# A change to a kernel

A Trainium2 kernel in raw Bass. Each change is traced through the code before it is run; then its result is given, and at the end why.

## The inputs

From the reference program:

~~~python
kernel_name = 'mk_cond_resid_d4_seqx_r2_0bb943'
~~~

The reference program's inputs, by name, type and shape:

~~~text
x: float32 [8, 512, 512]
fside_BxSxS_0: float32 [8, 512, 512]
itok_B_18_1004: int32 [8]
itok_B_0_5: int32 [8]
itok_B_0_8: int32 [8]
itok_B_0_3: int32 [8]
L0_cond_Wq: float32 [512, 512]
L0_cond_bq: float32 [512]
L0_cond_Wk: float32 [512, 512]
L0_cond_bk: float32 [512]
L0_cond_Wv: float32 [512, 512]
L0_cond_bv: float32 [512]
L0_cond_Wo: float32 [512, 512]
L0_cond_bo: float32 [512]
L0_cond_b_prev: float32 [1, 1, 512]
L0_cond_b_self: float32 [1, 1, 512]
L1_cond_braak_embed: float32 [6, 512]
L2_cond_W1: float32 [10, 512, 128]
L2_cond_b1: float32 [10, 128]
L2_cond_W2: float32 [10, 128, 512]
L2_cond_b2: float32 [10, 512]
L2_cond_gamma: float32 [10, 512]
L2_cond_beta: float32 [10, 512]
L3_cond_lora_A: float32 [4, 16, 512]
L3_cond_lora_B: float32 [4, 512, 16]
L3_cond_lang_embed: float32 [4, 512]
~~~

## The kernel

This version passes the check below. Parts that the changes do not touch are left out, as marked.

~~~python
from contextlib import ExitStack
import concourse.bass as bass
from concourse import mybir
F32 = mybir.dt.float32
F16 = mybir.dt.float16
I32 = mybir.dt.int32
ALU = mybir.AluOpType
ACT = mybir.ActivationFunctionType
AX_X = mybir.AxisListType.X
B, S, D = 8, 512, 512
H, DH = 16, 32
P = 128
NT = S // P
ND = D // P
NG, NJ = H // 4, 4
NSTEP = NG * NT
STAGES, LANGS, A, RLANGS, RANK = 6, 10, 128, 4, 16
SCALE = 1.0 / float(DH) ** 0.5
# ... lines 19 to 25 left out
DMAS_PER_STACK = 3 * NJ * 16
LOW_ROW = 32
LR = 32
NROWS = LOW_ROW + H
def order_mid(tail, head):
    adapters = []
# ... lines 32 to 42 stand in the diff
        return [("PART", n, step) for n in range(PARTS - 1)] + [step]
    slots = [("IN", NT), ("IN", NT + 1), ("PART", 0, ("K", 0)), ("IN", NT + 2), ("PART", 1, ("K", 0)),
             ("IN", NT + 3), ("K", 0)] + parts(("Q", 0)) + parts(("KS", 0))
    for g in range(1, NG):
        slots += parts(("K", g)) + parts(("Q", g)) + parts(("KS", g))
    for kind in ("VS", "V"):
        for n in range(NG):
            slots += parts((kind, n))
# ... lines 51 to 56 stand in the diff
        out += later.get(i, [])
        if maxima and i >= opens[maxima[0][1]]:
            out.append(maxima.pop(0))
        elif not maxima and not rows:
            out.append(("MROW",))
            rows = True
            late = i + PARTS
        if adapters:
            out += [a for a in (adapters.pop(0),) if a]
        if rows and not sums and i >= late and not adapters:
# ... lines 67 to 87 stand in the diff
    def give(bank, step):
        uses[bank].append(step)
    n = m = 0
    for step in order_mid(False, True):
        if step[0] == "IN":
            give((1, 3)[step[1] % 2], step)
        elif step[0] in ("Q", "K", "KS", "VS", "V"):
# ... lines 95 to 99 left out
        elif step[0] in ("MROW", "SROW"):
            give({"MROW": 4, "SROW": 6}[step[0]], step)
    for g in range(NG):
        give(3, ("SELF", g))
# ... lines 104 to 112 left out
    ring = {"X1T": (0, 1), "P1T": (0, 1), "S1": (2, 3), "PV1": (4, 6), "NIN": NIN_BANKS}
    for t in range(NT):
        give((4, 6)[t // 2], ("WO", t))
    for step in ORDER_L1:
        if step[0] in ring:
            give(ring[step[0]][step[1] % len(ring[step[0]])], step)
    for step in order_mid(True, False):
        if step[0] not in ("NORM", "SCALE", "SQ"):
            give(2, step)
    where = {step: (k, c) for k, steps in uses.items() for c, step in enumerate(steps)}
    return where, {k: len(steps) for k, steps in uses.items()}
WHERE, USES = plan_banks()
# ... lines 125 to 132 stand in the diff
               ("X3T", 1), ("SQ", 2), ("ADP", 3), ("LOW", 1), ("SQ", 3)] + norm[2]
            + [("LORA", 0), ("LORA", 1), ("SCALE", 2), ("X3T", 2), ("SCALE", 3), ("LOW", 2), ("X3T", 3),
               ("LORA", 2), ("LOW", 3), ("LORA", 3)])
def plan_last():
    order = [step for step in order_last() if step in WHERE and step[0] != "WO"]
    skip = [step for step in WHERE if step in order or step[0] == "NIN"]
    count = {k: (B - 1) * USES[k] + BEFORE[k] + min([WHERE[step][1] for step in skip if WHERE[step][0] == k]
                                                  + [USES[k]]) for k in USES}
    where = {}
    for step in order:
        k = ADAPTER_BANKS[step[1]] if step in ADAPTER_STEPS else WHERE[step][0]
        where[step] = (k, count[k])
        count[k] += 1
    return where
ADAPTER_STEPS = set(order_mid(True, False))
BEFORE = {k: NIN_BANKS.count(k) + (k == 2) for k in USES}
LAST = plan_last()
def build_program(nc, x, f, len_, stage_, lang_, rlang_, Wq, bq, Wk, bk, Wv, bv, Wo, bo, b_prev, b_self,
                  embed, W1, b1, W2, b2, gamma, beta, lora_A, lora_B, lang_embed, out):
    ctx = ExitStack()
    with ctx:
        def sb(name, shape, dt=F32):
            return ctx.enter_context(nc.sbuf_tensor(name, shape, dt))
        def sem(name):
            return ctx.enter_context(nc.semaphore(name))
# ... lines 158 to 163 stand in the diff
        bias_k = sb("bias_k", [P, NG])
        bias_ks = sb("bias_ks", [P, NG])
        bo_rows = sb("bo_rows", [P, D])
        head_cols = sb("head_cols", [P, NG, H])
        head_rows = sb("head_rows", [NROWS, NG, P], F16)
        tiles_in = sb("tiles_in", [P, NT, D])
        xT = sb("xT", [P, 2, ND, S], F16)
        fT = sb("fT", [P, 2, ND, S], F16)
        f16 = sb("f16", [P, 2, NT, D], F16)
        qk32 = sb("qk32", [P, 3, S])
        half = sb("half", [P, 2, 4, S], F16)
        prod = sb("prod", [P, S])
        KQ = sb("KQ", [P, NJ, NG, 2, S], F16)
        V = sb("V", [P, NT, D])
        vsT = sb("vsT", [P, NG, S])
        nmx = sb("nmx", [P, NT, H])
        esum = sb("esum", [P, NT, H])
        self2 = sb("self2", [H, 2, S])
        norms16 = sb("norms16", [NROWS, 2, S], F16)
        shift = sb("shift", [H, S], F16)
        big = sb("big", [P, 2, NJ, S])
        t1 = sb("t1", [P, S])
        t2 = sb("t2", [P, S])
        x1 = sb("x1", [P, NT, D])
        ecol = sb("ecol", [P, NT + ND * LR])
        q1 = sb("q1", [P, 2, D])
        q1T = sb("q1T", [P, 2, 2, ND, P], F16)
        p1_both = sb("p1_both", [P, 2, 2, S])
        nmax = sb("nmax", [P, 2])
        rsum = sb("rsum", [P, 2])
        rrec = sb("rrec", [P, NT])
# ... lines 195 to 214 left out
        p1T = p1_both[:, 1].bitcast(F16).rearrange("p a (h k n) -> p a h k n", h=2, k=NT)
# ... lines 216 to 223 left out
        mask16 = half[0:B, 0, 0, :]
        mask_dram = nc.dram_tensor("mask_rows", (B, S), F16, kind="Internal").ap()
# ... lines 226 to 230 left out
            if isinstance(b, int) and b == B - 1 and step in LAST:
                return LAST[step]
            k, c = WHERE[step]
            return k, b * USES[k] + (BEFORE[k] + c)
# ... lines 235 to 240 stand in the diff
        def wait_full(eng, step, b):
            k, c = place(step, b)
            eng.wait_ge(full[k], c + 1)
        def wait_read(eng, step, b):
            k, c = place(step, b)
            eng.wait_ge(free[k], c + 1)
        def done(step, b=0):
            return full[place(step, b)[0]]
        def read(step, b=0):
            return free[place(step, b)[0]]
# ... lines 251 to 255 left out
        consts = sem("consts")
# ... lines 257 to 267 left out
        mask_out = sem("mask_out")
        tile_in = [sem(f"tile_in{n}") for n in range(NT)]
        in_hi = sem("in_hi")
        f_hi = sem("f_hi")
        f_lo = sem("f_lo")
        qk_hi = sem("qk_hi")
        qk_lo = sem("qk_lo")
        stacked = [sem(f"stacked{g}") for g in range(NG)]
# ... lines 276 to 296 left out
        q1_done = sem("q1_done")
# ... lines 298 to 301 left out
        rec1 = sem("rec1")
# ... lines 303 to 320 left out
        def hi_lo(eng, out_ap, left, right, first=True, last=True, part=None):
            pairs = [(l[lh], r[rh]) for l, r in zip(left, right) for lh, rh in ((0, 0), (1, 0), (0, 1))]
            each = len(pairs) // PARTS
            at = range(len(pairs)) if part is None else range(part * each, (part + 1) * each)
            for n in at:
                mm = eng.matmul(out_ap, pairs[n][0], pairs[n][1], start=(first and n == 0),
                                stop=(last and n == len(pairs) - 1))
            return mm
        @block.gpsimd
        def _(eng):
            eng.memset(ident[:, :], 0.0).then_inc(consts, 1)
# ... lines 332 to 337 stand in the diff
                for g in range(NG):
                    v = head_rows32[:, g, :].rearrange("h (j d) -> h j d", j=NJ)
                    eng.wait_ge(sel_ready, 1 + NG * n + g)
                    eng.affine_select(out=v, in_=v, compare_op=ALU.not_equal, fill=1.0 / RS, base=-g - low,
                                      pattern=[[-NG, NJ], [0, DH]], channel_multiplier=1).then_inc(sel_ready, 1)
            eng.wait_ge(sel_ready, 1 + 2 * NG)
            eng.iota(kpos, pattern=[[1, S]], base=0, channel_multiplier=0,
                     allow_small_or_imprecise_dtypes=True).then_inc(sel_ready, 1)
            eng.wait_ge(sel_ready, 2 + 2 * NG)
            eng.memset(KQ[MASK_ROW:P, :, :, 1, :], BIG).then_inc(stack_rows, 1)
# ... lines 348 to 367 stand in the diff
                            wait_read(eng, ("ADP", t - 2), i)
                        else:
                            wait_used(eng, NSTEP - 1, i)
                        if t == 0:
                            eng.wait_ge(par_in, i * 96 + 96)
                        wait_read(eng, ("PV1", t), i)
                        eng.tensor_tensor(xb[:, t % 2, :], x1[:, t, :], b2r[:, :], ALU.add).then_inc(xb_done, 1)
                    elif step[0] == "NORM" and step[2] == 0:
                        for t in (step[1], step[1] + 1):
                            wait_full(eng, ("X2T", t), i)
                            eng.wait_ge(xb_done, i * NT + t + 1)
                            eng.tensor_tensor(x1[:, t, :], x1[:, t, :], br[:, :], ALU.add).then_inc(xg_done, 1)
                    elif step[0] == "SCALE":
                        t = step[1]
                        eng.wait_ge(normed, i * NT + t + 1)
                        eng.tensor_tensor(y[:, t % 2, :], y[:, t % 2, :], gr[:, :], ALU.mult).then_inc(scaled, 1)
                        eng.wait_ge(scaled, i * NT + t + 1)
                        eng.wait_ge(xg_done, i * NT + t + 1)
                        eng.tensor_tensor(x1[:, t, :], y[:, t % 2, :], x1[:, t, :], ALU.add).then_inc(x3_done, 1)
            def add_bo(i):
                eng.wait_ge(x_in, i * 16 + 16)
# ... lines 389 to 394 stand in the diff
                mid(True, True, i)
            add_bo(B - 1)
            mid(True, False, B - 1, [step for step in order_last() if step in ADAPTER_STEPS])
        @block.sync
        def _(eng):
# ... lines 400 to 402 left out
            def load_tile(n, b):
                src = x if n < NT else f
                t = n % NT
                if isinstance(b, int):
                    rows = src[b, t * P:(t + 1) * P, :]
                else:
                    rows = src[bass.ds(b, 1), t * P:(t + 1) * P, :].rearrange("a p n -> (a p) n")
                eng.dma_start(tiles_in[:, t, :], rows).then_inc(tile_in[t], 16)
            def whole(src, b):
                if isinstance(b, int):
                    return src[b].rearrange("(t p) n -> p t n", p=P)
                return src[bass.ds(b, 1), :, :].rearrange("a (t p) n -> p (a t) n", p=P)
            def mid(tail, head, i, order=None):
                b = i + 1 if tail else i
                for step in order or order_mid(tail, head):
                    if step[0] == "HALF":
                        g, k = step[2], int(step[1] == "K")
                        if g == 0 and k:
                            row = mask_dram[bass.ds(b, 1), :] if tail else mask_dram[b:b + 1, :]
                            if tail:
# ... lines 423 to 425 left out
                            eng.dma_start(KQ[MASK_ROW:MASK_ROW + 1, :, :, 0, :].rearrange("o j g n -> o (j g) n"),
                                          row.to_broadcast([H, S]).rearrange("(o h) n -> o h n", o=1)
                                          ).then_inc(mask_in, 16)
                        if not k:
                            eng.wait_ge(qk_lo, b * 2 * NG + 2 * g + 2)
                            for r, parts in enumerate((slice(0, 3, 2), slice(1, 3), slice(0, 4, 3))):
                                for j in range(NJ):
                                    eng.dma_start(KQ[r * DH:(r + 1) * DH, j, g, :, :],
                                                  half[j * DH:(j + 1) * DH, g % 2, parts, :]
                                                  ).then_inc(stacked[g], 16)
# ... lines 436 to 439 left out
                    elif step[0] == "LORA":
# ... lines 441 to 446 left out
                        eng.dma_start(dst, x1[:, t, :]).then_inc(stored, 16)
            def params(i):
# ... lines 449 to 452 left out
                eng.dma_start(x1[:, :, :], whole(x, i)).then_inc(x_in, 16)
# ... lines 454 to 464 left out
                for dst, src in ((b2r, b2), (gr, gamma), (br, beta)):
                    eng.dma_start(dst[:, :], src[bass.ds(lang, 1), :].to_broadcast([P, D])).then_inc(par_in, 16)
# ... lines 467 to 470 left out
            def swap_tiles(i):
                for n in range(NT):
                    wait_full(eng, ("NIN", n), i)
                    load_tile(n + NT, i + 1)
            def prefetch(i):
                for t in range(NT):
                    eng.wait_ge(f_lo, i * NT + t + 1)
                    load_tile(t, i + 1)
            load_weight(0)
            for n, v in enumerate((bq, bk, bv, b_self, b_prev)):
                flat = v if len(v.shape) == 1 else v.rearrange("a c n -> (a c n)")
# ... lines 482 to 488 left out
            eng.dma_start(bo_rows[:, :], bo.rearrange("(a n) -> a n", a=1).to_broadcast([P, D])).then_inc(bo_in, 16)
            swap_tiles(-1)
            eng.wait_ge(mask_made, 1)
            eng.dma_start(mask_dram, mask16).then_inc(mask_out, 16)
# ... lines 493 to 496 left out
            eng.wait_ge(mask_out, 16)
# ... lines 498 to 510 left out
        def _(eng):
            def weight_high(n):
                eng.wait_ge(w_in[n % 2], 16 * (n // 2 + 1))
                eng.activation(w_hi[:, W_ORDER[n], :, :], stage32[n % 2], ACT.Copy, scale=WS).then_inc(w_hi_done, 1)
            def take_high(step, b, big_t):
                n = step[1] % NT
                wait_full(eng, step, b)
                eng.activation(big_t[:, 0, :, n * P:(n + 1) * P], bank(step)[:, :].rearrange("p (t n) -> p t n", t=ND),
                               ACT.Copy).then_inc(in_hi, 1)
            def mid(tail, head, i, order=None):
                b = i + 1 if tail else i
                for step in order or order_mid(tail, head):
# ... lines 523 to 530 stand in the diff
                        if k and g >= 1:
                            eng.wait_ge(qk_lo, b * 2 * NG + 2 * g - 1)
                        elif k and tail:
                            eng.wait_ge(qk_lo, b * 2 * NG - 1)
                        elif not k and g >= 2:
                            eng.wait_ge(qk_lo, b * 2 * NG + 2 * g - 2)
                            wait_read(eng, ("KS", g - 2), b)
                        elif not k and tail:
                            eng.wait_ge(qk_lo, i * 2 * NG + 2 * NG - 2 + 2 * g)
                            wait_read(eng, ("KS", NG - 2 + g), i)
                        eng.activation(qk32[:, 2 if k else g % 2, :], bank(step, i)[:, :], ACT.Identity,
                                       bias=(bias_k if k else bias_q)[:, g:g + 1],
                                       scale=1.0 / WS if k else SCALE / WS).then_inc(read(step, i), 1)
                    elif kind == "VS":
                        wait_full(eng, step, b)
                        eng.activation(vsT[:, step[1], :], bank(step, i)[:, :], ACT.Copy, scale=1.0 / WS
                                       ).then_inc(read(step, i), 1)
                    elif kind == "V":
                        wait_full(eng, step, b)
                        eng.activation(V[:, step[1], :], bank(step, i)[:, :], ACT.Copy, scale=1.0 / WS
                                       ).then_inc(read(step, i), 1)
                    elif kind == "SMAX":
# ... lines 553 to 559 left out
                        ins.then_inc(read(step, i), 1)
                    elif kind == "NEG":
                        wait_full(eng, ("SELF", NG - 1), b)
                        if tail:
                            eng.wait_ge(norms_done, b)
                        for t in range(NT):
                            op = eng.activation(self2[:, 0, t * P:(t + 1) * P], lone[3][t * DH:t * DH + H, 0:P],
                                                ACT.Copy, scale=-1.0)
                        op.then_inc(read(("SELF", 0)), NG)
# ... lines 569 to 571 left out
                    elif kind == "X2T":
                        t = step[1]
                        wait_full(eng, step, i)
                        eng.activation(x2T[:, t % 2, :], bank(step, i)[:, :], ACT.Copy).then_inc(read(step, i), 1)
                    elif kind == "HID":
# ... lines 577 to 580 left out
                        eng.activation(hT[:, t % 2, :], bank(step, i)[:, 0:P], ACT.Relu, bias=b1c[:, :]
                                       ).then_inc(read(step, i), 1)
                    elif kind == "SQ":
# ... lines 584 to 587 left out
                    elif kind == "X3T":
                        t = step[1]
                        wait_full(eng, step, i)
                        eng.activation(x3T[:, t % 2, :], bank(step, i)[:, :], ACT.Copy).then_inc(read(step, i), 1)
                    elif kind == "LOW":
                        t = step[1]
                        wait_full(eng, step, i)
                        eng.activation(lowT[:, t % 2, :], bank(step, i)[:, 0:P], ACT.Identity,
                                       bias=ident[:, RANK:RANK + 1]
                                       ).then_inc(read(step, i), 1)
            def attention(i):
                wait_free(eng, ("NORMS", 0), i)
                for n in range(NSTEP):
# ... lines 601 to 603 left out
                    for u in range(2):
                        step = ("ST", g, k, u)
                        wait_full(eng, step, i)
                        eng.activation(big[:, n % 2, 2 * u:2 * u + 2, :], bank(step)[:, :, :], ACT.Exp
                                       ).then_inc(read(step), 1)
                wait_full(eng, ("PREPB",), i)
                eng.activation(lowB[:, :], lone[2][:, :], ACT.Copy).then_inc(read(("PREPB",)), 1)
                wait_full(eng, ("PREPA",), i)
                eng.activation(ecol[:, :], lone[3][:, 0:NT + ND * LR], ACT.Copy).then_inc(read(("PREPA",)), 1)
            def layer1(i, head, order=ORDER_L1):
                for step in order:
                    kind = step[0]
                    t = step[-1]
                    if kind == "NIN" and head:
                        take_high(step, i, xT)
                    elif kind == "X1T":
                        wait_full(eng, step, i)
                        eng.activation(q1T[:, t % 2, 0, :, :], bank(step, i)[:, :].rearrange("p (t n) -> p t n", t=ND),
                                       ACT.Copy).then_inc(q1_hi, 1)
                    elif kind == "WO":
# ... lines 624 to 627 left out
                        eng.activation(q1[:, t % 2, :], x1[:, t, :], ACT.Identity, bias=ecol[:, t:t + 1]
                                       ).then_inc(q1_done, 1)
                    elif kind == "S1":
                        eng.wait_ge(max1, i * NT + t + 1)
                        if t >= 2:
                            wait_full(eng, ("P1T", t - 2), i)
                        eng.activation(p1[:, t % 2, :], bank(step, i)[:, :], ACT.Exp, bias=nmax[:, t % 2:t % 2 + 1],
                                       accum_out=rsum[:, t % 2:t % 2 + 1]).then_inc(read(step, i), 1)
                    elif kind == "P1T":
                        wait_full(eng, step, i)
                        if t >= 2:
                            wait_full(eng, ("PV1", t - 2), i)
                        eng.activation(p1T[:, t % 2, 0, :, :], bank(step, i)[:, :].rearrange("p (t n) -> p t n", t=NT),
                                       ACT.Copy, scale=PS).then_inc(p1_hi, 1)
            weight_high(0)
            for n in range(NT):
                take_high(("NIN", n), -1, xT)
# ... lines 645 to 659 left out
        def _(eng):
# ... lines 661 to 663 left out
            eng.wait_ge(consts, 3)
# ... lines 665 to 675 left out
            eng.tensor_scalar(mask16, kpos, lens_f[:, 0:1], -BIG, ALU.is_ge, ALU.mult).then_inc(mask_made, 1)
            def weight_low(n):
                eng.wait_ge(w_hi_done, n + 1)
                eng.scalar_tensor_tensor(out=w_lo[:, W_ORDER[n], :, :], in0=stage32[n % 2], scalar=WS,
                                         in1=w_hi[:, W_ORDER[n], :, :], op0=ALU.mult, op1=ALU.subtract
# ... lines 681 to 684 left out
            def biases():
# ... lines 686 to 688 left out
                eng.tensor_tensor(bias_k[:, :], of_k[:, 1, :], cols[:, 4:8], ALU.add).then_inc(bias_done, 1)
                eng.tensor_tensor(t2[:, 0:4], pair[6][:, 1, 0:NG], cols[:, 0:4], ALU.add).then_inc(sums_done, 1)
                eng.tensor_tensor(t2[:, 4:8], of_k[:, 0, :], cols[:, 4:8], ALU.add).then_inc(sums_done, 1)
                eng.wait_ge(sums_done, 2)
                eng.tensor_scalar(bias_q[:, :], t2[:, 0:4], SCALE, None, ALU.mult).then_inc(bias_done, 1)
                eng.tensor_scalar(bias_ks[:, :], t2[:, 4:8], WS, None, ALU.mult).then_inc(bias_done, 1)
            def take_low(step, b, big_t, high_count):
                n = step[1] % NT
                at = slice(n * P, (n + 1) * P)
# ... lines 698 to 703 stand in the diff
                base = i * (NT // 2 * NEWTON) + t // 2 * NEWTON
                each = NEWTON // (NORM_PIECES - 1)
                for n in range(piece * each, min(piece * each + each, NEWTON)):
                    if n == 0:
# ... lines 708 to 710 left out
                    if n == 0:
                        op = eng.tensor_scalar(var, st[:, :, 2], 1.0 / D, EPS, ALU.mult, ALU.add)
                    elif n == 1:
                        op = eng.tensor_scalar(c_int, si[:, :, 3], 1, None, ALU.logical_shift_right)
                    elif n == 2:
                        op = eng.tensor_scalar(r_int, c_int, -1, 0x5F3759DF, ALU.mult, ALU.add)
                    elif n % 4 == 3:
                        op = eng.tensor_tensor(c, r, r, ALU.mult)
                    elif n % 4 == 0:
                        op = eng.tensor_tensor(c, c, var, ALU.mult)
                    elif n % 4 == 1:
                        op = eng.tensor_scalar(c, c, -0.5, 1.5, ALU.mult, ALU.add)
                    else:
                        op = eng.tensor_tensor(r, r, c, ALU.mult)
                    op.then_inc(newton, 1)
                if piece == NORM_PIECES - 1:
                    eng.wait_ge(newton, base + NEWTON)
                    for n in range(2):
                        eng.tensor_scalar(y[:, n, :], y[:, n, :], st[:, n, 1:2], st[:, n, 4:5], ALU.add, ALU.mult
                                          ).then_inc(normed, 1)
            def mid(tail, head, i, order=None):
                b = i + 1 if tail else i
                for step in order or order_mid(tail, head):
# ... lines 734 to 751 stand in the diff
                            wait_full(eng, ("SELF", NG - 1), i)
                        eng.scalar_tensor_tensor(out=prod[:, :], in0=bank(step, i)[:, :], scalar=bias_ks[:, g:g + 1],
                                                 in1=qk32[:, g % 2, :], op0=ALU.add, op1=ALU.mult
                                                 ).then_inc(read(step, i), 1)
# ... lines 756 to 763 left out
                    elif kind == "MROW":
                        wait_full(eng, step, b)
                        wait_read(eng, ("SELF", NG - 1), b)
                        if tail:
# ... lines 768 to 771 left out
                        eng.tensor_tensor(self2[:, 1, :], shift[:, :], bank(step, i)[0:H, 0, :], ALU.subtract
                                          ).then_inc(read(step, i), 1)
                        eng.tensor_tensor(self2[:, 0, :], shift[:, :], self2[:, 0, :], ALU.subtract
                                          ).then_inc(self_diff, 2)
                    elif kind == "SROW":
                        wait_full(eng, step, b)
                        eng.wait_ge(self_exp, b + 1)
                        eng.tensor_tensor(norms[:, 0, :], bank(step, i)[0:H, 0, :], self2[:, 1, :], ALU.mult
                                          ).then_inc(read(step, i), 1)
                        wait_read(eng, step, b)
                        eng.tensor_tensor(norms[:, 0, :], norms[:, 0, :], self2[:, 0, :], ALU.add).then_inc(den, 1)
                        eng.wait_ge(den, b * 2 + 1)
                        eng.reciprocal(norms[:, 0, :], norms[:, 0, :]).then_inc(den, 1)
                        if tail:
                            eng.wait_ge(stored, b * NT * 16)
                        eng.wait_ge(den, b * 2 + 2)
                        eng.tensor_tensor(norms[:, 1, :], norms[:, 0, :], self2[:, 0, :], ALU.mult
                                          ).then_inc(norms_done, 1)
                        eng.wait_ge(norms_done, b + 1)
                        eng.tensor_scalar(norms16[0:H, :, :], norms[:, :, :], RS, None, ALU.mult).then_inc(norms_hi, 1)
                        eng.wait_ge(norms_hi, b + 1)
                        eng.scalar_tensor_tensor(out=norms16[LOW_ROW:NROWS, :, :], in0=norms[:, :, :], scalar=RS,
                                                 in1=norms16[0:H, :, :], op0=ALU.mult, op1=ALU.subtract
                                                 ).then_inc(norms_lo, 1)
                    elif kind == "ADP":
# ... lines 797 to 801 left out
                        eng.scalar_tensor_tensor(out=y[:, t % 2, :], in0=bank(step, i)[:, :], scalar=1.0,
                                                 in1=xb[:, t % 2, :], op0=ALU.mult, op1=ALU.add,
                                                 accum_out=st[:, t % 2, 0:1]).then_inc(read(step, i), 1)
                        wait_read(eng, step, i)
                        eng.tensor_scalar(st[:, t % 2, 1:2], st[:, t % 2, 0:1], -1.0 / D, None, ALU.mult
# ... lines 807 to 809 left out
                    elif kind == "LORA":
                        t = step[1]
                        wait_full(eng, step, i)
                        eng.tensor_tensor(x1[:, t, :], bank(step, i)[:, :], x1[:, t, :], ALU.add
                                          ).then_inc(read(step, i), 1)
            def take_norms(g, i):
                wait_full(eng, ("NORMS", g), i)
                eng.tensor_copy(spread[:, g, :], lone[2][:, :]).then_inc(read(("NORMS", g)), 1)
                wait_full(eng, ("SELFW", g), i)
                wait_read(eng, ("VS", g), i)
                eng.tensor_tensor(vsT[:, g, :], lone[3][:, :], vsT[:, g, :], ALU.mult
                                  ).then_inc(read(("SELFW", g)), 1)
            def finish_group(g, i):
                wait_full(eng, ("PV", g), i)
                wait_read(eng, ("NORMS", g), i)
                eng.tensor_tensor(t1[:, :], bank(("PV", g))[:, :], spread[:, g, :], ALU.mult
                                  ).then_inc(read(("PV", g)), 1)
                wait_read(eng, ("PV", g), i)
                wait_read(eng, ("SELFW", g), i)
                eng.tensor_tensor(t2[:, :], t1[:, :], vsT[:, g, :], ALU.add).then_inc(att_f32, 1)
                eng.wait_ge(att_f32, i * NG + g + 1)
                eng.tensor_scalar(aT[:, 0, g, :], t2[:, :], cols[:, 8 + g:9 + g], None, ALU.add).then_inc(att_hi, 1)
                eng.wait_ge(att_hi, i * NG + g + 1)
                eng.scalar_tensor_tensor(out=aT[:, 1, g, :], in0=t2[:, :], scalar=cols[:, 8 + g:9 + g],
                                         in1=aT[:, 0, g, :], op0=ALU.add, op1=ALU.subtract).then_inc(att_lo, 1)
            def attention(i):
                eng.wait_ge(prep_in, i * 48 + 48)
# ... lines 837 to 848 stand in the diff
                    if kind == "NIN" and head:
                        take_low(step, i, xT, i * 2 * NT + (2 * NT + t + 1))
                    elif kind == "WO":
                        eng.wait_ge(x_bo, i * NT + t + 1)
                        wait_full(eng, step, i)
                        eng.scalar_tensor_tensor(out=x1[:, t, :], in0=bank(step, i)[:, t % 2, :], scalar=1.0 / WS,
                                                 in1=x1[:, t, :], op0=ALU.mult, op1=ALU.add
                                                 ).then_inc(read(step, i), 1)
                    elif kind == "X1T":
                        eng.wait_ge(q1_hi, i * NT + t + 1)
                        eng.tensor_tensor(q1T[:, t % 2, 1, :, :], bank(step, i)[:, :].rearrange("p (t n) -> p t n", t=ND),
                                          q1T[:, t % 2, 0, :, :], ALU.subtract).then_inc(read(step, i), 1)
                    elif kind == "S1":
                        wait_full(eng, step, i)
                        if t >= 2:
                            wait_read(eng, ("S1", t - 2), i)
                        eng.tensor_reduce(nmax[:, t % 2:t % 2 + 1], bank(step, i)[:, :], AX_X, ALU.max,
                                          negate=True).then_inc(max1, 1)
                    elif kind == "P1T":
                        wait_read(eng, ("S1", t), i)
                        eng.tensor_scalar(rrec[:, t:t + 1], rsum[:, t % 2:t % 2 + 1], PS, None, ALU.mult
                                          ).then_inc(sum1, 1)
                        eng.wait_ge(sum1, i * NT + t + 1)
                        eng.reciprocal(rrec[:, t:t + 1], rrec[:, t:t + 1]).then_inc(rec1, 1)
                        eng.wait_ge(p1_hi, i * NT + t + 1)
                        eng.scalar_tensor_tensor(out=p1T[:, t % 2, 1, :, :],
                                                 in0=bank(step, i)[:, :].rearrange("p (t n) -> p t n", t=NT), scalar=PS,
# ... lines 876 to 887 stand in the diff
                take_low(("NIN", n), -1, xT, n + 1)
            weight_low(1)
            bias_rows(1)
            biases()
# ... lines 892 to 894 left out
            eng.wait_ge(mask_out, 16)
# ... lines 896 to 907 left out
        def _(eng):
# ... lines 909 to 924 left out
            def weights(w, d, n):
                at = slice(n * P, (n + 1) * P)
                return w_hi[:, w, d, at], w_lo[:, w, d, at]
            def transpose4(step, src, b):
# ... lines 929 to 934 stand in the diff
                    if step == ("VS", 0) and isinstance(b, int):
                        eng.wait_ge(w_lo_done, 4)
                    if step == ("Q", 0):
                        wait_read(eng, ("IN", 2 * NT - 2), b)
                        wait_read(eng, ("IN", 2 * NT - 1), b)
# ... lines 940 to 944 left out
                else:
                    src = xT if kind == "K" else fT
                    left = [weights({"Q": 0, "K": 1, "KS": 1, "VS": 2}[kind], d, g) for d in range(ND)]
                    right = [(src[:, 0, d, :], src[:, 1, d, :]) for d in range(ND)]
                return hi_lo(eng, bank(step)[:, :], left, right, part=part)
            def mid(tail, head, i, order=None):
                b = i + 1 if tail else i
                for step in order or order_mid(tail, head):
                    kind = step[0]
                    if kind == "IN":
# ... lines 955 to 957 left out
                        transpose4(step, tiles_in[:, n, :], i)
                    elif kind == "PART":
                        project(step[2], step[1], b)
                    elif kind in ("Q", "K", "KS", "VS", "V"):
                        project(step, PARTS - 1, b).then_inc(done(step, i), 1)
                    elif kind == "SELF":
                        g = step[1]
                        if g == 0 and not tail:
# ... lines 966 to 968 left out
                        wait_read(eng, ("KS", g), b)
# ... lines 970 to 973 left out
                        mm.then_inc(done(step, i), 1)
                    elif kind == "SMAX":
                        _, g, u = step
                        t, q = divmod(u, 2)
                        if u == 0:
                            eng.wait_ge(stacked[g], b * DMAS_PER_STACK + DMAS_PER_STACK)
# ... lines 980 to 985 left out
                        mm.then_inc(done(step, i), 1)
                    elif kind == "MROW":
# ... lines 988 to 991 left out
                        mm.then_inc(done(step, i), 1)
                    elif kind == "SROW":
# ... lines 994 to 998 left out
                        mm.then_inc(done(step, i), 1)
                    elif kind == "X2T":
                        t = step[1]
                        wait_read(eng, ("PV1", t), i)
                        wait_free(eng, step, i)
                        transpose4(step, x1[:, t, :], i)
                    elif kind == "HID":
# ... lines 1006 to 1010 left out
                            mm = eng.matmul(bank(step, i)[:, 0:P], w1[:, d, :], x2T[:, t % 2, d * P:(d + 1) * P],
                                            start=(d == 0), stop=(d == ND - 1))
                        mm.then_inc(done(step, i), 1)
                    elif kind == "ADP":
# ... lines 1015 to 1020 stand in the diff
                        wait_free(eng, step, i)
                        transpose4(step, x1[:, t, :], i)
                    elif kind == "LOW":
                        t = step[1]
# ... lines 1025 to 1030 left out
                        mm.then_inc(done(step, i), 1)
                    elif kind == "LORA":
# ... lines 1033 to 1035 left out
                        eng.matmul(bank(step, i)[:, :], lowT[:, step[1] % 2, :], lowB[:, :], start=True, stop=True
                                   ).then_inc(done(step, i), 1)
            def scores(n, i):
                g, k = divmod(n, NT)
                for u in range(2):
# ... lines 1041 to 1045 left out
                    mm.then_inc(done(step), 1)
            def values(n, i):
# ... lines 1048 to 1058 left out
                mm.then_inc(pv_done if k < NT - 1 else done(("PV", g)), 1)
            def spread_norms(g, i):
                if g == 0:
                    eng.wait_ge(norms_lo, i + 1)
                for n, name in enumerate(("NORMS", "SELFW")):
                    wait_free(eng, (name, g), i)
                    eng.matmul(lone[2 + n][:, :], head_rows[:, g, :], norms16[:, n, :], start=True, stop=True
                               ).then_inc(done((name, g)), 1)
            def small_tables(i):
# ... lines 1068 to 1073 left out
                mm.then_inc(done(("PREPB",)), 1)
# ... lines 1075 to 1078 left out
                mm.then_inc(done(("PREPA",)), 1)
# ... lines 1080 to 1092 left out
            def next_x(step, i):
# ... lines 1094 to 1096 left out
                transpose4(step, tiles_in[:, n, :], i)
            def layer1(i, head, order=ORDER_L1):
                for step in order:
                    kind, t = step[0], step[-1]
                    if kind == "NIN" and head:
                        next_x(step, i)
                    elif kind == "WOP":
# ... lines 1104 to 1107 left out
                        hi_lo(eng, bank(("WO", t))[:, t % 2, :],
                              [(aT[:, 0, g, at], aT[:, 1, g, at]) for g in range(NG - 1)],
                              [(w_hi[:, 3, g, :], w_lo[:, 3, g, :]) for g in range(NG - 1)], last=False)
                    elif kind == "WO":
# ... lines 1112 to 1114 left out
                        hi_lo(eng, bank(step, i)[:, t % 2, :], [(aT[:, 0, g, at], aT[:, 1, g, at])],
                              [(w_hi[:, 3, g, :], w_lo[:, 3, g, :])], first=False).then_inc(done(step, i), 1)
                    elif kind == "X1T":
                        eng.wait_ge(q1_done, i * NT + t + 1)
                        wait_free(eng, step, i)
                        transpose4(step, q1[:, t % 2, :], i)
                    elif kind == "S1":
                        wait_read(eng, ("X1T", t), i)
                        wait_free(eng, step, i)
                        hi_lo(eng, bank(step, i)[:, :],
                              [(q1T[:, t % 2, 0, d, :], q1T[:, t % 2, 1, d, :]) for d in range(ND)],
                              [(fT[:, 0, d, :], fT[:, 1, d, :]) for d in range(ND)]).then_inc(done(step, i), 1)
                    elif kind == "P1T":
                        wait_read(eng, ("S1", t), i)
# ... lines 1129 to 1141 stand in the diff
                next_x(("NIN", n), -1)
            vector_rows(1)
            vector_cols(0)
            vector_cols(1)
            eng.wait_ge(w_lo_done, 2)
# ... lines 1147 to 1162 left out
_OUTS = [((B, S, D), 'float32')]
def kernel(**inputs):
# ... lines 1165 to 1170 left out
    for name in _INS:
        a = _np.ascontiguousarray(inputs[name])
        arrays[f"in_{name}_dram"] = a
        args.append(nc.dram_tensor(f"in_{name}_dram", a.shape, _mybir.dt.from_np(a.dtype), kind="ExternalInput").ap())
    for n, (shape, dtype) in enumerate(_OUTS):
        dt = _mybir.dt.from_np(_np.dtype(dtype))
        args.append(nc.dram_tensor(f"out_{n}_dram", shape, dt, kind="ExternalOutput").ap())
# ... lines 1178 to 1181 left out
~~~

## The check

Each version is built for the chip and then run in the instruction-level simulator with its race detector on. The run must end, and the outputs must be finite and agree with the reference within bounds. A version can fail by a data race, a semaphore race, a deadlock, NaN or inf, wrong values, a read of memory that it has not written, or a refusal by the build. The simulator fills memory that was never written with NaN and refuses most reads of bytes that still belong to an earlier tile.

## Change 1, to the kernel above

~~~diff
--- before.py
+++ after.py
@@ -32,11 +32,11 @@
     if tail:
         n0, n2 = ([("NORM", t, n) for n in range(NORM_PIECES)] for t in (0, 2))
         adapters = [("X2T", 0), None, ("HID", 0), None, ("ADP", 0), None, ("X2T", 1), ("SQ", 0), ("HID", 1), ("ADP", 1),
-                    ("SQ", 1), n0[0], ("X2T", 2), n0[1], ("HID", 2), n0[2], ("X2T", 3), n0[3], ("HID", 3), n0[4],
-                    n0[5], None, ("SCALE", 0), None, ("SCALE", 1), ("X3T", 0), None, ("LOW", 0), None, ("ADP", 2),
-                    None, ("ADP", 3), ("SQ", 2), ("LORA", 0), ("SQ", 3), ("X3T", 1), n2[0], ("LOW", 1), n2[1],
-                    n2[2], ("LORA", 1), n2[3], n2[4], n2[5], ("SCALE", 2), None, ("SCALE", 3), ("X3T", 2), None,
-                    ("LOW", 2), None, ("LORA", 2), ("X3T", 3), None, ("LOW", 3), None, ("LORA", 3)]
+                    None, ("SQ", 1)] + n0 + [None, ("SCALE", 0), None, ("SCALE", 1), ("X3T", 0), ("PV1", 2), None,
+                    ("LOW", 0), ("X2T", 2), None, ("PV1", 3), ("LORA", 0), ("HID", 2), None, ("X3T", 1), ("ADP", 2),
+                    ("X2T", 3), None, ("LOW", 1), ("HID", 3), ("SQ", 2), ("LORA", 1), ("ADP", 3), None, ("SQ", 3)] + n2 + [
+                    ("SCALE", 2), None, ("SCALE", 3), ("X3T", 2), None, ("LOW", 2), None, ("LORA", 2), ("X3T", 3),
+                    None, ("LOW", 3), None, ("LORA", 3)]
     if not head:
         return [step for step in adapters if step]
     def parts(step):
@@ -51,6 +51,9 @@
     opens = [slots.index(("Q", g)) + OPEN[g] for g in range(NG)]
     maxima = [("SMAX", g, u) for g in range(NG) for u in range(2 * NT)]
     out, later = [], {}
+    f16_at = slots.index(("KS", NG - 1)) + F16_AFTER
+    for n in range(NT):
+        later[f16_at + 2 * n] = [("F16", n)]
     rows = sums = False
     for i, step in enumerate(slots):
         out.append(step)
@@ -67,21 +70,22 @@
             out.append(("SROW",))
             sums = True
         if step[0] in ("K", "Q"):
-            later[i + 1] = [("HALF",) + step]
+            later.setdefault(i + 1, []).append(("HALF",) + step)
         if step[0] == "KS":
-            later[i + 2 * PARTS] = [("SELF", step[1])]
+            later.setdefault(i + 2 * PARTS, []).append(("SELF", step[1]))
         if step == ("VS", 2):
-            later[i + PARTS - 1] = [("NEG",)]
+            later.setdefault(i + PARTS - 1, []).append(("NEG",))
     assert rows and i >= max(later)
     return out + [a for a in adapters if a] + ([] if sums else [("SROW",)])
+F16_AFTER = 6
 OPEN = (16, 13, 13, 15)
 PARTS = 3
 NEWTON = 15
 NORM_PIECES = 6
 ORDER_L1 = [("WOP", 1), ("WOP", 2), ("WO", 0), ("WOP", 3), ("WO", 1), ("X1T", 0), ("WO", 2), ("WO", 3),
             ("X1T", 1), ("S1", 0), ("X1T", 2), ("S1", 1), ("X1T", 3), ("P1T", 0), ("S1", 2),
-            ("P1T", 1), ("PV1", 0), ("S1", 3), ("P1T", 2), ("PV1", 1), ("NIN", 0), ("P1T", 3), ("NIN", 1),
-            ("PV1", 2), ("NIN", 2), ("NIN", 3), ("PV1", 3)]
+            ("P1T", 1), ("PV1", 0), ("S1", 3), ("P1T", 2), ("NIN", 0), ("NIN", 1), ("PV1", 1), ("P1T", 3),
+            ("NIN", 2), ("NIN", 3)]
 NIN_BANKS = (3, 0, 3, 1)
 def plan_banks():
     uses = {k: [] for k in (0, 1, 2, 3, 4, 6)}
@@ -125,8 +129,7 @@
 ADAPTER_BANKS = (2, 3, 0, 1)
 def order_last():
     norm = {t: [("NORM", t, n) for n in range(NORM_PIECES)] for t in (0, 2)}
-    cut = ORDER_L1.index(("PV1", 1)) + 1
-    return ([step for step in ORDER_L1[:cut]]
+    return ([step for step in ORDER_L1[:-3] if step[0] != "NIN"]
             + [("X2T", 0), ("P1T", 3), ("HID", 0), ("X2T", 1), ("PV1", 2), ("ADP", 0), ("HID", 1), ("SQ", 0),
                ("PV1", 3), ("ADP", 1), ("SQ", 1), ("X2T", 2)] + norm[0]
             + [("HID", 2), ("X2T", 3), ("SCALE", 0), ("HID", 3), ("X3T", 0), ("SCALE", 1), ("ADP", 2), ("LOW", 0),
@@ -158,6 +161,7 @@
         ident = sb("ident", [P, P])
         w_hi = sb("w_hi", [P, 4, ND, D], F16)
         w_lo = sb("w_lo", [P, 4, ND, D], F16)
+        ones = sb("ones", [P, 1])
         vecs = sb("vecs", [20, P])
         cols = sb("cols", [P, 20])
         bias_q = sb("bias_q", [P, NG])
@@ -235,6 +239,9 @@
         def bank(step, b=0):
             k = place(step, b)[0]
             return lone[k] if k < 4 else pair[k]
+        def tile_of(step, b):
+            view = bank(step, b)
+            return view[:, 0, :] if len(view.shape) == 3 else view[:, :]
         def wait_free(eng, step, b):
             k, c = place(step, b)
             eng.wait_ge(free[k], c)
@@ -332,6 +339,8 @@
             eng.memset(head_cols[:, :, :], 0.0).then_inc(consts, 1)
             eng.memset(head_rows32[:, :, :], 0.0).then_inc(consts, 1)
             eng.wait_ge(consts, 3)
+            eng.memset(ones[:, :], 1.0).then_inc(consts, 1)
+            eng.wait_ge(consts, 4)
             eng.affine_select(out=ident[:, :], in_=ident[:, :], compare_op=ALU.not_equal, fill=1.0,
                               base=0, pattern=[[-1, P]], channel_multiplier=1).then_inc(sel_ready, 1)
             for n, low in enumerate((0, LOW_ROW)):
@@ -348,20 +357,29 @@
             eng.wait_ge(stack_rows, 1)
             eng.memset(KQ[MASK_ROW:P, :, :, 0, :], 1.0).then_inc(stack_rows, 1)
             eng.wait_ge(stack_rows, 2)
+            def split(high, low, src, high_done, count, low_done):
+                eng.tensor_tensor(high, src, ones[:, 0:1].to_broadcast([P, S]), ALU.mult).then_inc(high_done, 1)
+                eng.wait_ge(high_done, count)
+                eng.tensor_tensor(low, src, high, ALU.subtract).then_inc(low_done, 1)
             def mid(tail, head, i, order=None):
                 b = i + 1 if tail else i
                 for step in order or order_mid(tail, head):
-                    if step[0] == "IN":
-                        n = step[1] - NT
-                        eng.wait_ge(f_hi, b * NT + n + 1)
-                        eng.tensor_tensor(f16[:, 1, n, :], tiles_in[:, n, :], f16[:, 0, n, :], ALU.subtract
-                                          ).then_inc(f_lo, 1)
+                    if step[0] == "F16":
+                        n = step[1]
+                        wait_full(eng, ("IN", NT + n), b)
+                        if tail:
+                            wait_full(eng, ("PV1", NT - 1), i)
+                        split(f16[:, 0, n, :], f16[:, 1, n, :], tiles_in[:, n, :], f_hi, b * NT + n + 1, f_lo)
                     elif step[0] == "HALF":
                         g, k = step[2], int(step[1] == "K")
-                        eng.wait_ge(qk_hi, b * 2 * NG + 2 * g + 2 - k)
+                        wait_read(eng, step[1:], b)
+                        if g >= 2:
+                            eng.wait_ge(stacked[g - 2], b * DMAS_PER_STACK + DMAS_PER_STACK)
+                        elif tail:
+                            eng.wait_ge(stacked[NG - 2 + g], i * DMAS_PER_STACK + DMAS_PER_STACK)
                         hi = 0 if k else 2
-                        eng.tensor_tensor(half[:, g % 2, hi + 1, :], qk32[:, 2 if k else g % 2, :],
-                                          half[:, g % 2, hi, :], ALU.subtract).then_inc(qk_lo, 1)
+                        split(half[:, g % 2, hi, :], half[:, g % 2, hi + 1, :], qk32[:, 2 if k else g % 2, :],
+                              qk_hi, b * 2 * NG + 2 * g + 2 - k, qk_lo)
                     elif step[0] == "X2T":
                         t = step[1]
                         if t >= 2:
@@ -389,6 +407,7 @@
                 for t in range(NT):
                     eng.tensor_tensor(x1[:, t, :], x1[:, t, :], bo_rows[:, :], ALU.add).then_inc(x_bo, 1)
             eng.wait_ge(bo_in, 16)
+            eng.wait_ge(mask_out, 16)
             mid(False, True, 0)
             with eng.Fori(0, B - 1) as i:
                 add_bo(i)
@@ -523,8 +542,6 @@
                     kind = step[0]
                     if kind == "IN":
                         take_high(step, b, fT)
-                        n = step[1] - NT
-                        eng.activation(f16[:, 0, n, :], tiles_in[:, n, :], ACT.Copy).then_inc(f_hi, 1)
                     elif kind in ("Q", "K"):
                         g, k = step[1], int(kind == "K")
                         wait_full(eng, step, b)
@@ -698,6 +715,13 @@
                 eng.wait_ge(in_hi, high_count)
                 eng.tensor_tensor(big_t[:, 1, :, at], bank(step)[:, :].rearrange("p (t n) -> p t n", t=ND),
                                   big_t[:, 0, :, at], ALU.subtract).then_inc(read(step), 1)
+            def add_values(step, i):
+                t = step[1]
+                eng.wait_ge(rec1, i * NT + t + 1)
+                wait_full(eng, step, i)
+                eng.wait_ge(q1_done, i * NT + t + 1)
+                eng.scalar_tensor_tensor(out=x1[:, t, :], in0=tile_of(step, i), scalar=rrec[:, t:t + 1],
+                                         in1=x1[:, t, :], op0=ALU.mult, op1=ALU.add).then_inc(read(step, i), 1)
             def norm_piece(t, piece, i):
                 si = st[:, :, :].bitcast(I32)
                 var, r, c, c_int, r_int = st[:, :, 3], st[:, :, 4], st[:, :, 5], si[:, :, 5], si[:, :, 4]
@@ -734,18 +758,12 @@
                     kind = step[0]
                     if kind == "IN":
                         take_low(step, b, fT, b * 2 * NT + step[1] + 1)
-                    elif kind == "HALF":
-                        g, k = step[2], int(step[1] == "K")
-                        wait_read(eng, step[1:], b)
-                        if g >= 2:
-                            eng.wait_ge(stacked[g - 2], b * DMAS_PER_STACK + DMAS_PER_STACK)
-                        elif tail:
-                            eng.wait_ge(stacked[NG - 2 + g], i * DMAS_PER_STACK + DMAS_PER_STACK)
-                        eng.tensor_copy(half[:, g % 2, 0 if k else 2, :], qk32[:, 2 if k else g % 2, :]
-                                        ).then_inc(qk_hi, 1)
+                    elif kind == "PV1":
+                        add_values(step, i)
                     elif kind == "KS":
                         g = step[1]
                         wait_full(eng, step, b)
+                        wait_read(eng, ("Q", g), b)
                         if g >= 1:
                             wait_full(eng, ("SELF", g - 1), b)
                         elif tail:
@@ -837,12 +855,11 @@
                 for c in range(ND):
                     eng.tensor_copy(smallb4[:, :, c, 0:RANK], smallb[:, :, :]).then_inc(copied, 1)
                 take_norms(0, i)
-                for g in range(NG):
-                    if g < 2:
-                        take_norms(2 * g + 1, i)
+                finish_group(0, i)
+                for g in range(1, NG):
+                    take_norms(g, i)
+                for g in range(1, NG):
                     finish_group(g, i)
-                    if g < 1:
-                        take_norms(2, i)
             def layer1(i, head, order=ORDER_L1):
                 for step in order:
                     kind, t = step[0], step[-1]
@@ -876,12 +893,7 @@
                                                  in1=p1T[:, t % 2, 0, :, :], op0=ALU.mult, op1=ALU.subtract
                                                  ).then_inc(read(step, i), 1)
                     elif kind == "PV1":
-                        eng.wait_ge(rec1, i * NT + t + 1)
-                        wait_full(eng, step, i)
-                        eng.wait_ge(q1_done, i * NT + t + 1)
-                        eng.scalar_tensor_tensor(out=x1[:, t, :], in0=bank(step, i)[:, 0, :],
-                                                 scalar=rrec[:, t:t + 1], in1=x1[:, t, :],
-                                                 op0=ALU.mult, op1=ALU.add).then_inc(read(step, i), 1)
+                        add_values(step, i)
             weight_low(0)
             bias_rows(0)
             for n in range(NT):
@@ -929,6 +941,14 @@
                 for d in range(4):
                     mm = eng.transpose(bank(step, b)[:, d * P:(d + 1) * P], src[:, d * P:(d + 1) * P], ident[:, :])
                 mm.then_inc(done(step, b), 1)
+            def weigh_values(step, i):
+                t = step[1]
+                if t == 0:
+                    eng.wait_ge(f_lo, i * NT + NT)
+                wait_read(eng, ("P1T", t), i)
+                wait_free(eng, step, i)
+                hi_lo(eng, tile_of(step, i), [(p1T[:, t % 2, 0, k, :], p1T[:, t % 2, 1, k, :]) for k in range(NT)],
+                      [(f16[:, 0, k, :], f16[:, 1, k, :]) for k in range(NT)]).then_inc(done(step, i), 1)
             def project(step, part, b):
                 kind, g = step
                 if part == 0:
@@ -1015,6 +1035,8 @@
                         wait_free(eng, step, i)
                         eng.matmul(bank(step, i)[:, :], hT[:, step[1] % 2, :], w2[:, :], start=True, stop=True
                                    ).then_inc(done(step, i), 1)
+                    elif kind == "PV1":
+                        weigh_values(step, i)
                     elif kind == "X3T":
                         t = step[1]
                         eng.wait_ge(x3_done, i * NT + t + 1)
@@ -1129,13 +1151,7 @@
                         wait_free(eng, step, i)
                         transpose4(step, p1[:, t % 2, :], i)
                     elif kind == "PV1":
-                        if t == 0:
-                            eng.wait_ge(f_lo, i * NT + NT)
-                        wait_read(eng, ("P1T", t), i)
-                        wait_free(eng, step, i)
-                        hi_lo(eng, bank(step, i)[:, 0, :],
-                              [(p1T[:, t % 2, 0, k, :], p1T[:, t % 2, 1, k, :]) for k in range(NT)],
-                              [(f16[:, 0, k, :], f16[:, 1, k, :]) for k in range(NT)]).then_inc(done(step, i), 1)
+                        weigh_values(step, i)
             eng.wait_ge(free[2], 1)
             vector_rows(0)
             for n in range(NT):
~~~

### Trace

1. Hunks in order.
- `order_mid`: the adapter list is rebuilt; `("PV1", 2)` and `("PV1", 3)` join it.
- `later`: gains `("F16", n)`, with `setdefault` in place of assignment.
- `ORDER_L1`: loses PV1 2 and 3; NIN moves earlier.
- `order_last`: the cut becomes `[:-3]` without NIN.
- New tile `ones`; new helper `tile_of`.
- GpSimd: `ones` memset, `split`, F16, HALF, and a `mask_out` wait.
- ScalarE: the f16 high cast goes.
- VectorE: `add_values`, HALF removed, KS gains a Q wait, `take_norms` reordered.
- TensorE: `weigh_values` in both `mid` and `layer1`.

2. Slot positions. Indices 0 to 6 are the opening list, ending with K0 at 6. Then Q0 is 9, KS0 12, K1 15, Q1 18, KS1 21, K2 24, Q2 27, KS2 30, K3 33, Q3 36, KS3 39, VS0 42, VS2 48, VS3 51 and V3 63. `f16_at` is 39+6=45, so F16 falls at 45, 47, 49 and 51. `SELF 3` also falls at 45, and `setdefault` keeps both. HALF Q3 is at 37 and NEG at 50. The assert sees 63 >= 51.

3. Adapter positions, one entry per slot: X2T0 0, HID0 2, ADP0 4, X2T1 6, SQ1 11, n0 12 to 17, SCALE0 19, SCALE1 21, X3T0 22, PV1-2 23, LOW0 25, X2T2 26, PV1-3 28, LORA0 29, HID2 30, X3T1 32, ADP2 33, X2T3 34, LOW1 36, HID3 37, ADP3 40, n2 43 to 48, SCALE2 49, LORA3 61. That is 62 entries in 64 slots. The maxima open at 25, 31, 40 and 51 and finish at 58. MROW comes at 59 and `late` is 62, so SROW follows LORA3. Its `eng.wait_ge(stored, b * NT * 16)` therefore looks back to a store already listed.

4. Does the bank plan count the moved PV1 correctly? `ORDER_L1` now gives PV1 0 bank 4 and PV1 1 bank 6. `give(2, step)` puts PV1 2 and 3 in bank 2 between X3T0 and LORA0, the same order TensorE walks. `tile_of` selects `[:, 0, :]` only for three-dimensional pair views, and `lone` is used two-dimensionally elsewhere. Writer and reader both use it. Each bank 2 user calls `wait_free`: LOW0 waits for VectorE's `read(step, i)` from PV1 2. No bank overlap arises.

5. Last batch. `ORDER_L1[:-3]` drops P1T3, NIN2 and NIN3; the filter drops the other NINs. P1T3, PV1 2 and PV1 3 reappear in the appended list, so each occurs once. They now belong to `ADAPTER_STEPS`, so PV1 2 takes bank 0 and PV1 3 bank 1. Bank 0 runs P1T2, PV1 2, X2T2; bank 1 runs P1T3, PV1 3. `LAST` is counted in that same order. Whichever of `mid` or `layer1` receives PV1, VectorE and TensorE have a branch. The driver of the last batch on those engines is left out.

6. Can next-batch F16 overwrite f16 while PV1 2 or 3 still reads it? GpSimd waits `wait_full(eng, ("PV1", NT - 1), i)`. That matmul group is the last reader, and the Trainium skill's TensorE page states that matmuls complete in program order. PV1 3 at slot 28 also precedes F16 at 45, so the wait looks backward.

7. p1T across batches. PV1 2 and 3 read slots 0 and 1. ScalarE rewrites slot 0 at the next P1T0, after `wait_full` on transposes that TensorE issues later than those matmuls. Within a batch, P1T2 waits PV1 0 and P1T3 waits PV1 1, and both remain in `ORDER_L1` before those needs: PV1 1 stands before P1T3. VectorE keeps `rrec` until its own next `layer1`.

8. HALF on GpSimd. The branch waits the Q or K evacuation and the older stack DMA; then `split` writes high, waits `qk_hi`, then writes low. K0 gives 1, Q0 gives 2, K3 gives 7, Q3 gives 8, matching `2 * g + 2 - k`. ScalarE's K1 waits 1 and next-batch K0 waits `b * 2 * NG - 1`, so `qk32[2]` is free. The stack DMA waits 2g+2 on `qk_lo`, which covers both high and low. The first HALF overwrites `mask16`'s bytes in `half`; the new `eng.wait_ge(mask_out, 16)` covers the DMA's read. VectorE lost its Q ordering when HALF left, and KS regains it by `wait_read(eng, ("Q", g), b)`.

9. `ones`. The three memsets reach 3, GpSimd waits 3, the fourth makes 4, and it waits 4 before use. VectorE's `wait_ge(consts, 3)` is still met by the first three alone. The GpSimd operands are all SBUF: fp32 source, `[P,1]` broadcast with S = D = 512, f16 output. Nothing touches PSUM. `ones` itself holds four bytes per partition.

10. tiles_in. TensorE transposes it, and F16 waits `("IN", NT + n)`. Both GpSimd reads end before `f_lo`, on which `prefetch` waits. Could sync block on the later `f_lo` before issuing the stacks? `load_tile(t, i + 1)` under `f_lo` of batch i fits a call after batch i's `mid`; the call site is left out, so this stays a small risk.

11. Adapter order on shared buffers. X2T2 writes `x2T[0]` after HID0 on TensorE's in-order stream. HID2 rewrites `hT[0]` after ADP0. ADP2 at 33 follows SCALE0 at 19 for `y[0]`. GpSimd X2T2 waits ADP0's read before `xb[0]` and PV1 2's read before `x1`. X2T3 now falls between X3T1 and LOW1, which would matter only if x2T and x3T shared bytes. Those declarations are left out; the printed lines use two names.

12. `take_norms`. Old order: take 0, take 1, finish 0, take 2, take 3, finish 1. New order: take 0, finish 0, take 1, 2, 3, finish 1. Only take 1 moves, behind PV 0. TensorE's spread 1 needs only take 0; spread 2 needs take 1. A hang needs spread 2 issued before PV 0 ends, and the calling lines are left out. Take 2 already followed finish 0, so nothing printed shows such a need.

13. NIN earlier. NIN0 in bank 3 waits S1-3's reads, and NIN1 in bank 0 waits P1T2's. ScalarE, VectorE and TensorE follow the same list, and every dependency points backward. The `in_hi` counts keep NIN order.

14. Weighing. No printed line yields a race, a wrong count or a cycle. The remaining risk lies in the unseen calls of `spread_norms` and `prefetch`, and in aliases. The riskiest new access is the GpSimd rewrite of f16 against the delayed PV1 3, closed by `wait_full(eng, ("PV1", NT - 1), i)`. The forecast is a pass, with a hang as the likeliest alternative.

Verdict before the run: it passes the check (chance of passing: 77 in 100).

### Result

The version passed the check.

## Why change 1 passed

A near version failed with a data race:

~~~text
RaceCondition: Single-core race (core 0)
READ(qk32) without proper synchronization with prior op WRITE(qk32) which is Activation instruction #14, but this READ is only synchronized with Activation instructions through #13.
Prior Instruction I-907 : ACT Activation wait:S[full1]>=4 out=[dt.float32@qk32_set:[[1536, 128], [1, 512]]] in=[dt.float32@bank1_set:[[512, 128], [1, 512]], dt.float32@bias_q_set:[[4, 128], [1, 1]], 0.002762135864009951, 0] func=ActivationFunctionType.Identity  update:S[free1]++1
[cut]
~~~

From that version to this one:

~~~diff
--- before.py
+++ after.py
@@ -130,5 +130,5 @@
 def order_last():
     norm = {t: [("NORM", t, n) for n in range(NORM_PIECES)] for t in (0, 2)}
-    return (ORDER_L1[:-3]
+    return ([step for step in ORDER_L1[:-3] if step[0] != "NIN"]
             + [("X2T", 0), ("P1T", 3), ("HID", 0), ("X2T", 1), ("PV1", 2), ("ADP", 0), ("HID", 1), ("SQ", 0),
                ("PV1", 3), ("ADP", 1), ("SQ", 1), ("X2T", 2)] + norm[0]
@@ -764,4 +764,5 @@
                         g = step[1]
                         wait_full(eng, step, b)
+                        wait_read(eng, ("Q", g), b)
                         if g >= 1:
                             wait_full(eng, ("SELF", g - 1), b)
~~~

On the VectorE, KS reads `in1=qk32[:, g % 2, :]`, which the ScalarE writes when it evacuates Q. Before the change, HALF ran on the VectorE and called `wait_read(eng, step[1:], b)` for Q. That ordered the later KS on the same engine, since the HALF of Q stands two slots before that group's KS in `order_mid`. The change moves HALF and its wait to GpSimd, so this ordering leaves the VectorE.

KS's `wait_full(eng, step, b)` says that the KS matmuls ended, but not that the Q evacuation did. The TensorE can finish them while the Q evacuation on the ScalarE is still running, and `wait_full(eng, ("SELF", g - 1), b)` concerns the previous group. The added `wait_read(eng, ("Q", g), b)` closes this, since the Q evacuation itself carries `.then_inc(read(step, i), 1)`.

The near version lacks that line. Its message names a write of `qk32` by an Activation with `bias_q` and scale 0.00276, which is the Q evacuation, updating `S[free1]`. The reader is cut off. Of the printed readers of `qk32`, HALF on GpSimd calls `wait_read(eng, step[1:], b)` first, which leaves KS's `scalar_tensor_tensor`, and the version with the added wait passed. The rule comes from the message: a read must be synchronized with the prior write on the other engine. The architecture page agrees that engines synchronize only through semaphores. The other hunk, on NIN in `order_last`, does not explain this message.

On a chip. No chip run of this version is shown, and a pass in the simulator leaves that open.

The trace in hindsight. The forecast was right. Step 8 decided it: it saw that VectorE "lost its Q ordering when HALF left" and closed that with the added wait. Step 14 ranked the f16 rewrite as the riskiest access instead, though the near version broke at Q. No step that bears on the result is false; in step 5, "They now belong to `ADAPTER_STEPS`" holds for PV1 2 and PV1 3 but not for P1T3, which `order_mid` does not list. Steps 5, 10, 11 and 12 rested partly on lines left out: the driver of the last batch, the `prefetch` call, the buffer declarations and the `spread_norms` calls. The pass settles for the checker the hang doubts of 10 and 12, and the alias doubt of 11.

To carry over. When a step moves to another engine and takes its waits along, check each later read on the old engine that had relied on those waits, and find the wait that now orders it after the writer.
